# A change to a kernel

A Trainium2 kernel in raw Bass. Each change is traced through the code before it is run; then its result is given, and at the end why.

## The inputs

The reference program's inputs, by name, type and shape:

~~~text
x: float32 [32, 128, 128]
ctx_1024: float32 [32, 128, 128]
mask_Bx1xSxS2_ff0: float32 [32, 1, 128, 128]
mask_Bx1xSxS2_ik1: int32 [32, 1, 128, 128]
L0_xattn_wo_w: float32 [128, 128]
L0_xattn_wo_b: float32 [128]
L0_ffn_Wr: float32 [128, 8]
L0_ffn_br: float32 [8]
L0_ffn_W1: float32 [8, 128, 512]
L0_ffn_b1: float32 [8, 512]
L0_ffn_W2: float32 [8, 512, 128]
L0_ffn_b2: float32 [8, 128]
L1_xattn_wq: float32 [128, 128]
L1_xattn_wk: float32 [128, 128]
L1_xattn_wv: float32 [128, 128]
L1_xattn_wo: float32 [128, 128]
L1_xattn_bq: float32 [128]
L1_xattn_bk: float32 [128]
L1_xattn_bv: float32 [128]
L1_xattn_bo: float32 [128]
L1_ffn_clip_x: float32 [1]
L1_ffn_clip_down: float32 [1]
L1_ffn_w_gate: float32 [352, 128]
L1_ffn_w_up: float32 [352, 128]
L1_ffn_w_down: float32 [128, 352]
L2_xattn_Wq: float32 [128, 128]
L2_xattn_bq: float32 [128]
L2_xattn_Wk: float32 [128, 128]
L2_xattn_bk: float32 [128]
L2_xattn_Wv: float32 [128, 128]
L2_xattn_bv: float32 [128]
L2_xattn_Wo: float32 [128, 128]
L2_xattn_bo: float32 [128]
L2_ffn_slot_init: float32 [64, 128]
L2_ffn_slot_scale: float32 [64, 1]
L2_ffn_w1: float32 [64, 256]
L2_ffn_b1: float32 [64]
L2_ffn_w2: float32 [64, 64]
L2_ffn_b2: float32 [64]
L2_ffn_gru_wih: float32 [384, 128]
L2_ffn_gru_whh: float32 [384, 128]
L2_ffn_gru_bih: float32 [384]
L2_ffn_gru_bhh: float32 [384]
L2_ffn_wv: float32 [128, 128]
L2_ffn_bv: float32 [128]
L2_ffn_wo: float32 [128, 128]
L2_ffn_bo: float32 [128]
L2_ffn_tau: float32 [1]
L3_xattn_Wq: float32 [128, 1024]
L3_xattn_Wkv: float32 [128, 2048]
L3_xattn_Wout: float32 [1024, 128]
L3_xattn_bout: float32 [128]
L3_ffn_sw1: float32 [128, 256]
L3_ffn_sw2: float32 [128, 256]
L3_ffn_sw3: float32 [256, 128]
L3_ffn_ew1: float32 [8, 128, 256]
L3_ffn_ew2: float32 [8, 128, 256]
L3_ffn_ew3: float32 [8, 256, 128]
L3_ffn_rw: float32 [128, 8]
L3_ffn_rb: float32 [8]
~~~

## The kernel

This version passes the check below. Parts that the changes do not touch are left out, as marked.

~~~python
from contextlib import ExitStack
import concourse.bass as bass
import numpy as np
from concourse import mybir
F32 = mybir.dt.float32
BF16 = mybir.dt.bfloat16
F16 = mybir.dt.float16
I32 = mybir.dt.int32
ALU = mybir.AluOpType
ACT = mybir.ActivationFunctionType
AX = mybir.AxisListType.X
RMAX = bass.bass_isa.ReduceOp.max
P = 128
B, S, D = 32, 128, 128
G = 4
NG = B // G
T = G * S
H = 16
# ... lines 19 to 21 left out
BLK = 8
NU = G * H // BLK
E0, HID0 = 8, 512
C0 = HID0 // P
# ... lines 26 to 32 left out
EPS = 1e-5
MAGIC = 1.5 * 2.0 ** 23
# ... lines 35 to 41 stand in the diff
          ("wvs", 128), ("wos", 128), ("slot", 128), ("slot_scale", 1), ("rw3", E3),
          ("hm", 4), ("hms", 4), ("below", E0 * E0)]
# ... lines 44 to 54 stand in the diff
    for name, n in cols:
        out[name] = (at, n)
        at += n
# ... lines 58 to 67 stand in the diff
        def sem(name):
            return stack.enter_context(nc.semaphore(name))
        x_all = sb("x_all", [P, B, D])
        h_all = sb("h_all", [P, NG * NC1, T])
        big = sb("big", [P, max(BIG0, BIG3)])
# ... lines 73 to 81 left out
        ones = sb("ones", [P, P])
# ... lines 83 to 93 left out
        xm = sb("xm", [P, G, D])
        yTm = sb("yTm", [P, T])
# ... lines 96 to 99 left out
        yT = sb("yT", [P, T])
        qT = sb("qT", [P, T])
# ... lines 102 to 112 left out
        on = sb("on", [P, BLK, DH + 1])
# ... lines 114 to 117 left out
        ctxTl = oT
        hT = sb("hT", [P, 8, T])
# ... lines 120 to 126 stand in the diff
        def W(name, p=P):
            a, n = W_AT[name]
            return w[0:p, a:a + n]
# ... lines 130 to 132 left out
        def row_bcast(name, n):
            return R(name).unsqueeze(1).to_broadcast([P, n, R_AT[name][1]])
# ... lines 135 to 142 stand in the diff
        small_loaded = sem("small_loaded")
        large_loaded = sem("large_loaded")
        out_stored = sem("out_stored")
        setup_v = sem("setup_v")
        w_rounded = sem("w_rounded")
        w_turned = sem("w_turned")
        diag_ready = sem("diag_ready")
        scales_psum = sem("scales_psum")
# ... lines 151 to 156 stand in the diff
            counted.append(s)
            return s
        group_loaded = isem("group_loaded")
        group_loaded2 = isem("group_loaded2")
        mask_loaded = isem("mask_loaded")
        class Stream:
            def __init__(self, name, x, y, yT):
                self.x, self.y, self.yT = x, y, yT
                self.x_ready = isem(f"x_ready_{name}")
                self.ln_stats = isem(f"ln_stats_{name}")
                self.ln_mean = isem(f"ln_mean_{name}")
                self.ln_var = isem(f"ln_var_{name}")
                self.ln_rstd = isem(f"ln_rstd_{name}")
                self.y_ready = isem(f"y_ready_{name}")
                self.yT_psum = isem(f"yT_psum_{name}")
                self.yT_ready = isem(f"yT_ready_{name}")
                self.st = sb(f"st_{name}", [P, G, 6])
                self.mv = sb(f"mv_{name}", [P, G, 2])
# ... lines 175 to 181 stand in the diff
        x_kept = isem("x_kept")
        x_copied = isem("x_copied")
        down_psum = isem("down_psum")
        steps = isem("steps")
        router_steps = isem("router_steps")
        def attention_sems(n):
            names = ["q_psum", "k_psum", "v_psum", "q_col", "k_col", "v_row", "v_hi", "v_rest", "v_mid", "v_ready",
                     "q_ready", "scores", "masked", "maxed", "exps", "transposed", "p_hi", "p_lo", "pv",
                     "o_read", "o_recip", "normed", "oT_psum", "oT_ready", "out_psum", "bias_added",
                     "chunk_added"]
# ... lines 192 to 199 stand in the diff
                 "aT", "gates_psum", "rz_in", "rz", "n_in", "n", "new", "newT_psum", "newT", "val_psum", "val",
                 "oT_psum", "oT", "out_psum", "bias_added"]}
        def linker(v, semaphore):
            count = [0]
            def link(m):
                count[0] += 1
                m.then_inc(semaphore, 1)
                v.wait_ge(semaphore, count[0])
            return link
        def layernorm_stats_dve(v, f, n, x_number):
            if x_number:
                v.wait_ge(f.x_ready, x_number)
            for b in range(G):
                m = v.bn_stats(f.st[:, b, :], f.x[:, b, :])
            m.then_inc(f.ln_stats, 1)
            v.wait_ge(f.ln_stats, n)
            for b in range(G):
                m = v.bn_aggr(f.mv[:, b, :], f.st[:, b, :])
            m.then_inc(f.ln_mean, 1)
            v.wait_ge(f.ln_mean, n)
            v.tensor_scalar(f.ve[:, :], f.mv[:, :, 1], EPS, None, ALU.add).then_inc(f.ln_var, 1)
# ... lines 221 to 237 left out
        def copy_yT_act(a, f, n, bank, out):
            a.wait_ge(f.yT_psum, n)
            a.activation(out, ps[:, bank, :], ACT.Copy).then_inc(f.yT_ready, 1)
        def project_k_pe(pe, s, wk, of):
            pe.matmul(ps[:, 1, :], wk, of[:, :], start=True, stop=True).then_inc(s["k_psum"], 1)
        def project_q_pe(pe, s, f, n, wq):
            pe.wait_ge(f.yT_ready, n)
            pe.matmul(ps[:, 0, :], wq, f.yT[:, :], start=True, stop=True).then_inc(s["q_psum"], 1)
# ... lines 246 to 249 left out
        def attention_pe(pe, s, k_in, before_pv, between):
# ... lines 251 to 254 left out
            for t in range(NU + 2):
                if t < NU:
# ... lines 257 to 259 left out
                    for k in range(BLK):
                        j, a = divmod(k, 2)
                        at = 32 * (2 * c + a)
# ... lines 263 to 307 left out
        def keys_act(a, s, bk):
            a.wait_ge(s["k_psum"], 1)
            a.activation(kT[:, :], ps[:, 1, :], ACT.Identity, bias=bk).then_inc(s["k_col"], 1)
# ... lines 311 to 321 left out
        def queries_act(a, s, bq):
            a.wait_ge(s["q_psum"], 1)
            a.activation(qT[:, :], ps[:, 0, :], ACT.Identity, bias=bq).then_inc(s["q_col"], 1)
        def attention_act(a, s, v_src, between):
            for t in range(NU + 2):
# ... lines 327 to 335 left out
                if t < NU:
# ... lines 337 to 339 left out
                    for k in range(BLK):
                        m = a.activation(pb[:, u % 2, k * S:(k + 1) * S], src[:, k * S:(k + 1) * S], ACT.Exp,
                                         bias=nm[:, u % 2, k:k + 1])
# ... lines 343 to 349 left out
        def values_pool(g, s, v_src):
            heads = v_src[:, :, :].rearrange("p b (h d) -> p (b h) d", h=H)
            rest = r0[:, :, :].rearrange("p b (h d) -> p (b h) d", h=H)
# ... lines 353 to 414 left out
        def router_dve(v, link, bias):
            v.wait_ge(moe["logits"], 1)
# ... lines 417 to 424 left out
            link(v.tensor_tensor(cmp_b[:, :, :], cmp_b[:, :, :],
                                 W("below").unsqueeze(1).to_broadcast([P, G, E0 * E0]), ALU.mult))
            v.tensor_tensor(lg[:, :, :], lg[:, :, :], gs[:, 0:G].unsqueeze(2).to_broadcast([P, G, E0]),
# ... lines 428 to 434 stand in the diff
            link(v.tensor_reduce(gs[:, G:2 * G], gate[:, :, :], AX, ALU.add))
            link(v.reciprocal(gs[:, 2 * G:3 * G], gs[:, G:2 * G]))
            v.tensor_tensor(gate[:, :, :], gate[:, :, :], gs[:, 2 * G:3 * G].unsqueeze(2).to_broadcast([P, G, E0]),
                            ALU.mult).then_inc(moe["gates"], 1)
            v.wait_ge(moe["gates"], 1)
        def router_act(a):
            a.wait_ge(moe["shifted"], 1)
            a.activation(gate[:, :, :], lg[:, :, :], ACT.Exp).then_inc(moe["gate_exp"], 1)
        def expert_pe(pe, e, chunks, w_out):
            if e == 0:
                pe.wait_ge(moe["shifted"], 1)
            else:
                pe.wait_ge(moe["combined"], e)
            for b in range(G):
                for c in range(chunks):
                    m = pe.matmul(ps[:, 7, b * D:(b + 1) * D], hT[:, (e * chunks + c) % 8, b * S:(b + 1) * S],
                                  w_out[:, e, c, :], start=(c == 0), stop=(c == chunks - 1))
            m.then_inc(moe["expert"], 1)
        def combine_dve(v, e, gated):
            v.wait_ge(moe["expert"], e + 1)
            if e:
                v.wait_ge(moe["combined"], e)
            for b in range(G):
                m = v.scalar_tensor_tensor(xm[:, b, :], ps[:, 7, b * D:(b + 1) * D],
                                           gate[:, b, e:e + 1] if gated else 1.0, xm[:, b, :], ALU.mult, ALU.add)
            m.then_inc(moe["combined"], 1)
        HALF0, HALF1, OUTPUT = range(3)
        def item_order(n_experts):
            order = [HALF0, HALF1]
# ... lines 464 to 476 stand in the diff
                for n in table.get((place, t), ()):
                    work(n)
            return between
        def extended(between, extra):
            def both(place, t):
# ... lines 482 to 536 stand in the diff
                sp.dma_start(w[:, :], w_d).then_inc(small_loaded, 16)
                sp.dma_start(rows[:, :], r_d.partition_broadcast(P)).then_inc(small_loaded, 16)
                for k, src in enumerate((wg_d, wu_d)):
                    for c, (at, m) in enumerate(CH1):
# ... lines 541 to 547 stand in the diff
                g.memset(ones[:, :], 1.0)
# ... lines 549 to 552 left out
                g.memset(va[:, :, :, 0, DH:DH + 1], 1.0).then_inc(setup_g, 1)
# ... lines 554 to 559 stand in the diff
                v.tensor_copy(identb[:, :], ident).then_inc(w_rounded, 1)
# ... lines 561 to 597 left out
            def _(pe):
# ... lines 599 to 618 left out
                pe.matmul(ps[:, 4, 0:3 * D], hsT[:, :], W("whh"), start=True, stop=True).then_inc(slots_psum, 1)
            @block.scalar
            def _(a):
                a.wait_ge(small_loaded, 16 * n_small)
                a.activation(sc[:, 6:7], R("clip_x"), ACT.Sigmoid)
                a.activation(sc[:, 7:8], R("clip_down"), ACT.Sigmoid)
        first, last = counted[0].num, counted[-1].num
        assert [s.num for s in counted] == list(range(first, last + 1))
        def next_iteration():
            nc.gpsimd.sem_clear(range(first, last + 1))
            nc.all_engine_barrier()
        def mask0_add(v, out, scores, b):
            return v.tensor_tensor(out, scores, mask0[:, b, :].unsqueeze(1).to_broadcast([P, BLK, S]), ALU.add)
# ... lines 632 to 635 left out
        s1 = dict(att_b, has_mask=True, has_projections=True, k_there=(att_b["k_col"], 1))
# ... lines 637 to 639 left out
        def x_group(g):
            return x_all[:, bass.ds(g * G, G), :]
        A_START, A_STEPS0, A_MID, A_STEPS1, A_END = PLAN_A
        first0 = A_START
# ... lines 644 to 650 stand in the diff
                front.x = x_group(g0)
                experts.x = x_group(g0)
            if has_1:
# ... lines 654 to 666 stand in the diff
                    if has_0:
# ... lines 668 to 677 stand in the diff
                def _(pe):
                    def items(*numbers):
                        if has_m:
                            for n in numbers:
                                experts0_pe(pe, order0[n])
                    def late_yT():
                        if has_0:
                            pe.wait_ge(s0["masked"], NU)
                        transpose_y_pe(pe, late, 1, 0)
# ... lines 687 to 706 stand in the diff
                    if has_0:
                        attention_oT_pe(pe, s0)
                    def out_0(place, t):
                        if has_0 and (place, t) == (0, 0):
                            attention_out_pe(pe, s0, W("wo0"))
                    if has_1:
                        attention_pe(pe, s1, kT, (front.x_ready, 1) if has_0 else None,
                                     extended(beside(items, order0, first1, A_STEPS1, PE_PLACES), out_0))
# ... lines 715 to 732 stand in the diff
                    def items(*numbers):
# ... lines 734 to 758 stand in the diff
                    if has_1:
# ... lines 760 to 766 stand in the diff
                        copy_yT_act(a, experts, 1, 7, yTm[:, :])
                @block.gpsimd
# ... lines 769 to 776 stand in the diff
                        g.tensor_tensor(x_group(g1), x_group(g1), row_bcast("bo1", G), ALU.add)\
                            .then_inc(s1["bias_added"], 1)
                        if has_0:
                            g.wait_ge(front.x_ready, 1)
                        values_pool(g, s1, o)
                    if has_0:
                        layernorm_pool(g, experts, 1)
                    if has_1:
                        layernorm_pool(g, late, 2)
                @block.vector
                def _(v):
                    router_link = linker(v, router_steps)
                    link = linker(v, steps)
                    def items(*numbers):
                        if has_m:
                            for n in numbers:
                                experts0_dve(v, order0[n])
                    def late_mask():
                        v.wait_ge(mask_loaded, 16)
                        link(v.tensor_scalar(mask1[:, :, :], mask1i[:, :, :], 0.0, NEG, ALU.is_equal, ALU.mult))
                        v.tensor_scalar(mask1[:, :, :], mask1[:, :, :], 100.0, None, ALU.add)
                    def late_apply():
# ... lines 799 to 826 stand in the diff
                    if has_1:
# ... lines 828 to 830 left out
                    def out_0(place, t):
                        if has_0 and (place, t) == (3, 0):
# ... lines 833 to 836 left out
                            v.scalar_tensor_tensor(x_group(g0), r0[:, :, :], 0.0, x_group(g0), ALU.max, ALU.add)\
# ... lines 838 to 859 stand in the diff
                        v.tensor_tensor(x_group(g1), tiles(4), x_group(g1), ALU.add).then_inc(late.x_ready, 1)
                        layernorm_stats_dve(v, late, 2, 1)
                        layernorm_apply_dve(v, late, 2)
                        v.wait_ge(late.y_ready, 2)
# ... lines 864 to 894 left out
        with nc.Fori(0, NG // UNROLL_B) as i:
            with nc.Block() as block:
# ... lines 897 to 930 left out
                def _(v):
                    link = linker(v, steps)
# ... lines 933 to 1066 left out
        front.x, experts.x = xg, xm
# ... lines 1068 to 1085 left out
                    def items(*numbers):
                        if experts_too:
                            for n in numbers:
                                experts3_pe(pe, order3[n], alone)
# ... lines 1090 to 1262 left out
                    def items(*numbers):
                        if experts_too:
                            for n in numbers:
                                experts3_act(a, order3[n], alone)
# ... lines 1267 to 1371 left out
                    def items(*numbers):
                        if experts_too:
                            for n in numbers:
                                experts3_dve(v, order3[n], alone)
# ... lines 1376 to 1526 left out
def kernel(**inputs):
# ... lines 1528 to 1532 left out
    def pad(v):
        return np.concatenate([v, np.zeros((P - v.shape[0], v.shape[1]), v.dtype)], axis=0)
    h_of = np.arange(P) // DH % 4
    head = (h_of[:, None] == np.arange(4)[None, :]).astype(np.float32)
# ... lines 1537 to 1543 stand in the diff
        "bq2": col(a["L2_xattn_bq"]), "bk2": col(a["L2_xattn_bk"]),
# ... lines 1545 to 1547 left out
        "slot": np.tile(a["L2_ffn_slot_init"], (2, 1)), "slot_scale": np.tile(a["L2_ffn_slot_scale"], (2, 1)),
# ... lines 1549 to 1558 left out
    def down(v, chunks):
        return v.reshape(v.shape[0], chunks, P, v.shape[2]).transpose(2, 0, 1, 3).reshape(P, -1)
# ... lines 1561 to 1566 stand in the diff
    arrays = {
# ... lines 1568 to 1574 stand in the diff
        "wg": a["L1_ffn_w_gate"], "wu": a["L1_ffn_w_up"], "wd": a["L1_ffn_w_down"],
# ... lines 1576 to 1584 left out
~~~

## The check

Each version is built for the chip and then run in the instruction-level simulator with its race detector on. The run must end, and the outputs must be finite and agree with the reference within bounds. A version can fail by a data race, a semaphore race, a deadlock, NaN or inf, wrong values, a read of memory that it has not written, or a refusal by the build. The simulator fills memory that was never written with NaN and refuses most reads of bytes that still belong to an earlier tile. The race detector takes semaphore waits and drains, with what follows from them, as order. Queue order serves between TensorE's matmuls and transposes, except in the row-tile case below; on another engine it does not order a compute instruction's write after an earlier compute instruction's read, whatever the distance. It also counts as data races, when nothing orders them, two engines on one PSUM bank and 32-partition quadrant, reads included; two matmuls from different row tiles of one tiling mode into one bank and quadrant; and two Pool instructions in which different Q7 cores both read or both write the same 16 partitions, the cores being counted from each operand's start partition. A wait on an engine's compute instruction covers its earlier compute instructions. Most reads of SBUF or PSUM bytes last written under another tensor's name are refused, padding included.

## Change 1, to the kernel above

~~~diff
--- before.py
+++ after.py
@@ -35,7 +35,7 @@
 QMAX = 127.0
 NEG = -1.0e30
 PSCALE = 2.0 ** 14
-W_COLS = [("ident", 128), ("wo0", 128), ("wr0", E0), ("b1_0", E0 * C0), ("b2_0", 128),
+W_COLS = [("ident", 128), ("wo0", 128), ("wr0", E0), ("b2_0", 128),
           ("wq1", 128), ("wk1", 128), ("wv1", 128), ("wo1", 128), ("bq1", 1), ("bk1", 1),
           ("wq2", 128), ("wk2", 128), ("wv2", 128), ("wo2", 128), ("bq2", 1), ("bk2", 1),
           ("w1x", HR), ("w1m", HR), ("w2s", SLOTS), ("b1s", 1), ("wih", 3 * D), ("whh", 3 * D),
@@ -44,11 +44,11 @@
 R_COLS = [("br0", E0), ("wo_b0", D), ("bv1", D), ("bo1", D), ("bv2", D), ("bo2", D), ("b2s", SLOTS),
           ("bih", 3 * D), ("bhh", 3 * D), ("bvs", D), ("bos", D), ("bout3", D), ("rb3", E3),
           ("clip_x", 1), ("clip_down", 1), ("tau", 1)]
-PE_PLACES = (1, 2)
-ACT_PLACES = (1, 2)
-DVE_PLACES = (1, 2)
+PE_PLACES = (1, 2, 2)
+ACT_PLACES = (1, 2, 2)
+DVE_PLACES = (1, 2, 2)
 DVE_OUTPUT_PLACE = 3
-PLAN_A = (2, (2, 1, 2, 1, 1, 2, 1, 1), 1, (1, 2, 1, 1, 2, 1, 1, 1), 0)
+PLAN_A = (0, (0, 0, 0, 2, 3, 3, 3, 3), 2, (3, 3, 3, 3, 2, 3, 3, 2), 0)
 PLAN_C = (0, (2, 2, 2, 2, 2, 1, 2, 0, 1, 1))
 def places(cols):
     at, out = 0, {}
@@ -58,10 +58,21 @@
     return out, at
 W_AT, W_N = places(W_COLS)
 R_AT, R_N = places(R_COLS)
-BIG0 = 2 * E0 * HID0
+NT = 2 * T // P + E0 - 1
+NQ = (NT + 3) // 4
+NWS = 4
+WT0 = 2 * HID0 + C0
+TURN = NWS * WT0
+TURN_T = TURN + NT * D
+BACK = TURN_T + NT * D
+CONST = BACK + 2 * G * D
+RANK_CONST = P + 16 + 4
+GATE_T = CONST + RANK_CONST
+INDEX = GATE_T + T
+BIG0 = INDEX + 48
 BIG3 = 4 * IC3 * D + 3 * (E3 + 1) * HID3
 NE3 = E3 + 1
-def build(nc, x_d, ctx_d, ctxT_d, mask0_d, mask1_d, w_d, r_d, big0_d, big3_d, wg_d, wu_d, wd_d, out_d):
+def build(nc, x_d, ctx_d, ctxT_d, mask0_d, mask1_d, w_d, r_d, rank_d, we0_d, big3_d, wg_d, wu_d, wd_d, out_d):
     with ExitStack() as stack:
         def sb(name, shape, dt=F32):
             return stack.enter_context(nc.sbuf_tensor(name, shape, dt))
@@ -120,7 +131,8 @@
         lg = sb("lg", [P, G, E0])
         cmp_a = sb("cmp_a", [P, G, E0 * E0])
         cmp_b = sb("cmp_b", [P, G, E0 * E0])
-        sel = sb("sel", [P, G, E0])
+        sel_z = sb("sel_z", [P, G + 1, E0])
+        sel = sel_z[:, 0:G, :]
         gate = sb("gate", [P, G, E0])
         gs = sb("gs", [P, 4 * G])
         ps = stack.enter_context(nc.psum_tensor("ps", [P, 8, 512], F32))
@@ -135,8 +147,24 @@
         def tiles(k, n=D):
             return ps[:, k, 0:G * n].rearrange("p (b n) -> p b n", b=G)
         ident = W("ident")
-        w1_0 = big[:, 0:E0 * HID0].rearrange("p (e c m) -> p e c m", e=E0, c=C0)
-        w2_0 = big[:, E0 * HID0:BIG0].rearrange("p (e c m) -> p e c m", e=E0, c=C0)
+        ws0 = big[:, 0:NWS * WT0].rearrange("p (s n) -> p s n", s=NWS)
+        w1_0 = ws0[:, :, 0:HID0].rearrange("p s (c m) -> p s c m", c=C0)
+        w2_0 = ws0[:, :, HID0:2 * HID0].rearrange("p s (c m) -> p s c m", c=C0)
+        b1_0 = ws0[:, :, 2 * HID0:WT0]
+        xs = big[:, TURN:TURN_T].rearrange("p (t d) -> p t d", t=NT)
+        xsT = big[:, TURN_T:BACK]
+        yg = big[:, BACK:CONST].rearrange("p (k d) -> p k d", k=2 * G)
+        tri = big[:, CONST:CONST + P]
+        iota = big[0:1, CONST + P:CONST + P + NT]
+        fills = big[:, CONST + P + 16:CONST + P + 20]
+        gateT = big[0:E0, GATE_T:GATE_T + T]
+        idx = big[:, INDEX:INDEX + 8].bitcast(I32)
+        idx_late = big[:, INDEX + 8:INDEX + 16].bitcast(I32)
+        gab = big[:, INDEX + 16:INDEX + 24]
+        gab_late = big[:, INDEX + 24:INDEX + 32]
+        tile_e = big[0:1, INDEX + 32:INDEX + 32 + NT].bitcast(I32)
+        xs_d = nc.dram_tensor("sorted_in", (NT * P, D), F32).ap()
+        ys_d = nc.dram_tensor("sorted_out", (NT * P, D), F32).ap()
         q3_w, k3_w, v3_w, o3_w = (big[:, i * IC3 * D:(i + 1) * IC3 * D].rearrange("p (c m) -> p c m", c=IC3)
                                   for i in range(4))
         f3 = big[:, 4 * IC3 * D:BIG3].rearrange("p (w e c m) -> p w e c m", w=3, e=NE3, c=C3)
@@ -151,6 +179,7 @@
         slots_ready = sem("slots_ready")
         slots_psum = sem("slots_psum")
         setup_g = sem("setup_g")
+        sorted_zero = sem("sorted_zero")
         counted = []
         def isem(name):
             s = sem(name)
@@ -175,7 +204,6 @@
                 self.ve = sb(f"ve_{name}", [P, G])
                 self.rs = sb(f"rs_{name}", [P, G])
         front = Stream("front", xg, y, yT)
-        gateT = qT[0:E0, :]
         expert_y = hT[:, 7, :].rearrange("p (b d) -> p b d", b=G)
         experts = Stream("experts", xm, expert_y, yTm)
         late = Stream("late", None, y, yT)
@@ -192,8 +220,10 @@
             return {name: isem(f"{name}_{n}") for name in names}
         att_a = attention_sems("a")
         att_b = attention_sems("b")
+        weights_loaded = [isem(f"weights_loaded_{n}") for n in range(NWS)]
         moe = {name: isem(f"moe_{name}") for name in
-               ["logits", "logit_row", "shifted", "gate_exp", "gates", "gateT_psum", "gateT", "hid_psum",
+               ["sel", "rank", "index", "tiles", "scattered", "sorted_loaded", "xT_psum", "xT", "turned_back",
+                "stored", "gathered", "first_added", "b2_added", "logits", "logit_row", "shifted", "gate_exp", "gates", "gateT_psum", "gateT", "hid_psum",
                 "hid_act", "hid_dve", "expert", "combined", "b2_psum", "silu", "gated", "gate_psum"]}
         slot = {name: isem(f"slot_{name}") for name in
                 ["hid_psum", "hid", "logits", "shifted", "exps", "alpha", "in_psum", "in_ready", "wsum", "aT_psum",
@@ -428,7 +458,8 @@
                             ALU.subtract).then_inc(moe["shifted"], 1)
             link(v.tensor_tensor(cmp_a[:, :, :], cmp_a[:, :, :], cmp_b[:, :, :], ALU.add))
             link(v.tensor_reduce(sel[:, :, :], ca, AX, ALU.add))
-            link(v.tensor_scalar(sel[:, :, :], sel[:, :, :], 2.0, None, ALU.is_lt))
+            v.tensor_scalar(sel[:, :, :], sel[:, :, :], 2.0, None, ALU.is_lt).then_inc(moe["sel"], 1)
+            v.wait_ge(moe["sel"], 1)
         def router_gates_dve(v, link):
             v.wait_ge(moe["gate_exp"], 1)
             link(v.tensor_tensor(gate[:, :, :], gate[:, :, :], sel[:, :, :], ALU.mult))
@@ -464,13 +495,40 @@
             for e in range(n_experts - 1):
                 order += [3 * (e + 1) + HALF0, 3 * e + OUTPUT, 3 * (e + 1) + HALF1]
             return order + [3 * (n_experts - 1) + OUTPUT]
-        order0, order3 = item_order(E0), item_order(NE3)
+        order3 = item_order(NE3)
+        def sorted_order():
+            order = []
+            for t in range(NT + 2):
+                if t < NT and t % 4 == 0:
+                    order.insert(max(0, len(order) - 2), ("turn", t // 4))
+                if t < NT:
+                    order.append(("hidden", t))
+                if t >= 2:
+                    order.append(("output", t - 2))
+                    if (t - 2) % 4 == 3 or t - 2 == NT - 1:
+                        order.append(("back", (t - 2) // 4))
+            return order
+        order0 = sorted_order()
+        bank0, bank0_before, last_in_bank = {}, {}, {}
+        for item in order0:
+            if item[0] in ("turn", "hidden"):
+                bank0[item] = 5 + len(bank0) % 2
+                bank0_before[item] = last_in_bank.get(bank0[item])
+                last_in_bank[bank0[item]] = item
+        hidden_there, hidden_in = {}, {5: 0, 6: 0}
+        for kind, n in order0:
+            if kind == "hidden":
+                bank = bank0[kind, n]
+                hidden_in[bank] += 1
+                hidden_there[n] = (moe["hid_act" if bank == 5 else "hid_dve"], hidden_in[bank])
+        def quad(q):
+            return 4 * q, min(4 * q + 4, NT)
         def beside(work, order, first, counts, places, output_place=None):
             table, n = {}, first
             for t, count in enumerate(counts):
                 at = 0
                 for i in range(count):
-                    at = max(at, output_place if order[n] % 3 == OUTPUT and output_place is not None else places[i])
+                    at = max(at, output_place if output_place is not None and order[n] % 3 == OUTPUT else places[i])
                     table.setdefault((at, t), []).append(n)
                     n += 1
             def between(place, t):
@@ -482,55 +540,161 @@
                 extra(place, t)
                 between(place, t)
             return both
-        def experts0_pe(pe, n):
-            e, kind = divmod(n, 3)
-            if kind == OUTPUT:
-                pe.wait_ge(moe["hid_act"], 2 * (e + 1))
-                pe.wait_ge(moe["hid_dve"], 2 * (e + 1))
-                expert_pe(pe, e, C0, w2_0)
-                return
-            for c in (2 * kind, 2 * kind + 1):
-                k = e * C0 + c
-                if k >= 2:
-                    pe.wait_ge(moe["hid_act" if k % 2 == 0 else "hid_dve"], k // 2)
-                pe.matmul(ps[:, 5 + k % 2, :], w1_0[:, e, c, :], yTm[:, :], start=True, stop=True)\
-                    .then_inc(moe["hid_psum"], 1)
-        def experts0_act(a, n):
-            e, kind = divmod(n, 3)
-            if kind != OUTPUT:
-                k = e * C0 + 2 * kind
-                a.wait_ge(moe["hid_psum"], k + 1)
-                if k >= 8:
-                    a.wait_ge(moe["expert"], (k - 8) // C0 + 1)
-                a.activation(hT[:, k % 8, :], ps[:, 5, :], ACT.Relu, bias=W("b1_0")[:, k:k + 1])\
-                    .then_inc(moe["hid_act"], 1)
-        def experts0_dve(v, n):
-            e, kind = divmod(n, 3)
-            if kind == OUTPUT:
-                combine_dve(v, e, True)
-                return
-            k = e * C0 + 2 * kind + 1
-            v.wait_ge(moe["hid_psum"], k + 1)
-            if k >= 8:
-                v.wait_ge(moe["expert"], (k - 8) // C0 + 1)
-            v.tensor_scalar(hT[:, k % 8, :], ps[:, 6, :], W("b1_0")[:, k:k + 1], 0.0, ALU.add, ALU.max)\
-                .then_inc(moe["hid_dve"], 1)
+        def experts0_pe(pe, item):
+            kind, n = item
+            if kind in ("turn", "hidden"):
+                before = bank0_before[item]
+                if before is None:
+                    pe.wait_ge(*((moe["gateT"], 1) if bank0[item] == 5 else (moe["b2_added"], 1)))
+                elif before[0] == "turn":
+                    pe.wait_ge(moe["xT"], before[1] + 1)
+                else:
+                    pe.wait_ge(*hidden_there[before[1]])
+            if kind == "turn":
+                first, end = quad(n)
+                if n == 0:
+                    pe.wait_ge(moe["sorted_loaded"], 16)
+                for t in range(first, end):
+                    m = pe.transpose(ps[:, bank0[item], (t - first) * P:(t - first + 1) * P], xs[:, t, :], ident)
+                m.then_inc(moe["xT_psum"], 1)
+            elif kind == "hidden":
+                pe.wait_ge(moe["xT"], n // 4 + 1)
+                pe.wait_ge(weights_loaded[n % NWS], 16 * (n // NWS + 1))
+                for c in range(C0):
+                    m = pe.matmul(ps[:, bank0[item], c * P:(c + 1) * P], w1_0[:, n % NWS, c, :],
+                                  xsT[:, n * P:(n + 1) * P], start=True, stop=True)
+                m.then_inc(moe["hid_psum"], 1)
+            elif kind == "output":
+                pe.wait_ge(*hidden_there[n])
+                if n % 4 == 0 and n:
+                    pe.wait_ge(moe["turned_back"], n // 4)
+                for c in range(C0):
+                    m = pe.matmul(ps[:, 7, (n % 4) * D:(n % 4 + 1) * D], hT[:, n % 4, c * P:(c + 1) * P],
+                                  w2_0[:, n % NWS, c, :], start=(c == 0), stop=(c == C0 - 1))
+                m.then_inc(moe["expert"], 1)
+        def experts0_act(a, item):
+            kind, n = item
+            if kind == "turn":
+                first, end = quad(n)
+                a.wait_ge(moe["xT_psum"], n + 1)
+                a.activation(xsT[:, first * P:end * P], ps[:, bank0[item], 0:(end - first) * P], ACT.Copy)\
+                    .then_inc(moe["xT"], 1)
+            elif kind == "hidden" and bank0[item] == 5:
+                a.wait_ge(moe["hid_psum"], n + 1)
+                if n >= 4:
+                    a.wait_ge(moe["expert"], n - 3)
+                for c in range(C0):
+                    m = a.activation(hT[:, n % 4, c * P:(c + 1) * P], ps[:, bank0[item], c * P:(c + 1) * P], ACT.Relu,
+                                     bias=b1_0[:, n % NWS, c:c + 1])
+                m.then_inc(moe["hid_act"], 1)
+            elif kind == "back":
+                first, end = quad(n)
+                a.wait_ge(moe["expert"], end)
+                a.activation(xs[:, first:end, :].rearrange("p t d -> p (t d)"), ps[:, 7, 0:(end - first) * D], ACT.Copy)\
+                    .then_inc(moe["turned_back"], 1)
+        def experts0_dve(v, item):
+            kind, n = item
+            if kind == "hidden" and bank0[item] == 6:
+                v.wait_ge(moe["hid_psum"], n + 1)
+                if n >= 4:
+                    v.wait_ge(moe["expert"], n - 3)
+                for c in range(C0):
+                    m = v.tensor_scalar(hT[:, n % 4, c * P:(c + 1) * P], ps[:, bank0[item], c * P:(c + 1) * P],
+                                        b1_0[:, n % NWS, c:c + 1], 0.0, ALU.add, ALU.max)
+                m.then_inc(moe["hid_dve"], 1)
+        def rank_pe(pe):
+            pe.wait_ge(moe["sel"], 1)
+            pe.matmul(ps[:, 7, 0:(G + 1) * E0], tri, sel_z[:, :, :].rearrange("p b e -> p (b e)"), start=True, stop=False)
+            for b in range(G):
+                m = pe.matmul(ps[:, 7, (b + 1) * E0:(G + 1) * E0].rearrange("p (b e) -> p b e", e=E0), ones[:, :],
+                              sel_z[:, b:b + 1, :].to_broadcast([P, G - b, E0]), start=False, stop=(b == G - 1))
+            m.then_inc(moe["rank"], 1)
+        def rank_dve(v, link):
+            filled = cmp_a[:, 0, 0:4 * E0].rearrange("p (e j) -> p e j", e=E0)
+            n_tiles = cmp_a[:, 0, 32:40]
+            before = cmp_a[:, 0, 40:48]
+            after = cmp_a[:, 0, 48:56]
+            product = cmp_a[:, 1, :].rearrange("p (e f) -> p e f", e=E0)
+            pos = cmp_a[:, 2, 0:G * E0].rearrange("p (b e) -> p b e", b=G)
+            part = cmp_a[:, 2, 32:64].rearrange("p (b e) -> p b e", b=G)
+            later = cmp_a[:, 3, 0:G]
+            both = cmp_a[:, 3, G:2 * G]
+            n_before = cmp_a[0:1, 3, 16:16 + NT]
+            compared = cmp_b[0:1, 0:2, :].rearrange("p a n -> p (a n)")[:, 0:NT * E0].rearrange("p (t e) -> p t e", t=NT)
+            is_later = cmp_b[:, 2, 0:G * E0].rearrange("p (b e) -> p b e", b=G)
+            rest = cmp_b[:, 3, 0:G * E0].rearrange("p (b e) -> p b e", b=G)
+            total = ps[:, 7, G * E0:(G + 1) * E0]
+            v.wait_ge(moe["rank"], 1)
+            link(v.tensor_tensor(filled, total.unsqueeze(2).to_broadcast([P, E0, 4]),
+                                 fills.unsqueeze(1).to_broadcast([P, E0, 4]), ALU.is_gt))
+            link(v.tensor_reduce(n_tiles, filled, AX, ALU.add))
+            link(v.tensor_tensor(product, n_tiles.unsqueeze(1).to_broadcast([P, E0, E0]),
+                                 W("below").rearrange("p (e f) -> p e f", e=E0), ALU.mult))
+            link(v.tensor_reduce(before, product, AX, ALU.add))
+            link(v.scalar_tensor_tensor(pos, before.unsqueeze(1).to_broadcast([P, G, E0]), float(P),
+                                        ps[:, 7, 0:G * E0].rearrange("p (b e) -> p b e", b=G), ALU.mult, ALU.add))
+            link(v.tensor_tensor(pos, pos, sel, ALU.mult))
+            v.tensor_reduce(both, pos, AX, ALU.add)
+            link(v.tensor_reduce(later, pos, AX, ALU.max))
+            v.tensor_tensor(idx[:, 0:G], both, later, ALU.subtract)
+            v.tensor_copy(idx[:, G:2 * G], later).then_inc(moe["index"], 1)
+            link(v.tensor_tensor(after, before, n_tiles, ALU.add))
+            link(v.tensor_tensor(compared, iota.unsqueeze(2).to_broadcast([1, NT, E0]),
+                                 after[0:1, :].unsqueeze(1).to_broadcast([1, NT, E0]), ALU.is_ge))
+            link(v.tensor_reduce(n_before, compared, AX, ALU.add))
+            v.tensor_scalar(tile_e, n_before, float(E0 - 1), None, ALU.min).then_inc(moe["tiles"], 1)
+            link(v.tensor_tensor(is_later, pos, later.unsqueeze(2).to_broadcast([P, G, E0]), ALU.is_equal))
+            link(v.tensor_tensor(part, gate[:, :, :], is_later, ALU.mult))
+            v.tensor_reduce(gab[:, G:2 * G], part, AX, ALU.add)
+            link(v.tensor_tensor(rest, gate[:, :, :], part, ALU.subtract))
+            link(v.tensor_reduce(gab[:, 0:G], rest, AX, ALU.add))
         def gates_pe(pe):
-            pe.wait_ge(moe["hid_act"], 2 * E0)
+            pe.wait_ge(moe["gates"], 1)
             for b in range(G):
                 m = pe.transpose(ps[0:E0, 5, b * S:(b + 1) * S], gate[:, b, :], ident)
             m.then_inc(moe["gateT_psum"], 1)
         def gates_dve(v):
             v.wait_ge(moe["gateT_psum"], 1)
-            v.tensor_copy(gateT[:, :], ps[0:E0, 5, :]).then_inc(moe["gateT"], 1)
+            v.tensor_copy(gateT, ps[0:E0, 5, :]).then_inc(moe["gateT"], 1)
         def biases_pe(pe):
             pe.wait_ge(moe["gateT"], 1)
-            pe.wait_ge(moe["hid_dve"], 2 * E0)
             for b in range(G):
                 m = pe.matmul(ps[:, 6, b * D:(b + 1) * D], gateT[:, b * S:(b + 1) * S], W("b2_0", E0),
                               start=True, stop=True)
             m.then_inc(moe["b2_psum"], 1)
-        n_small, n_large = 9, 2
+        def scatter_pool(g):
+            g.wait_ge(moe["index"], 1)
+            for k in range(2 * G):
+                g.indirect_dma_start(xs_d, bass.IndirectOffsetOnAxis(ap=idx[:, k:k + 1], axis=0),
+                                     expert_y[:, k % G, :], None).then_inc(moe["scattered"], 16)
+        def gather_pool(g):
+            for k in range(2 * G):
+                g.indirect_dma_start(yg[:, k, :], None, ys_d,
+                                     bass.IndirectOffsetOnAxis(ap=idx_late[:, k:k + 1], axis=0))\
+                    .then_inc(moe["gathered"], 16)
+        def sorted_sp(sp, gathers):
+            def load(t):
+                e = sp.value_load(tile_e[:, t:t + 1], min_val=0, max_val=E0 - 1)
+                sp.dma_start(ws0[:, t % NWS, :], we0_d[bass.ds(e, 1), :, :].rearrange("e p n -> p (e n)"))\
+                    .then_inc(weights_loaded[t % NWS], 16)
+            sp.wait_ge(moe["tiles"], 1)
+            for t in range(NWS):
+                load(t)
+            sp.wait_ge(moe["scattered"], 16 * 2 * G)
+            sp.dma_start(xs[:, :, :], xs_d.rearrange("(t p) d -> p t d", p=P)).then_inc(moe["sorted_loaded"], 16)
+            if gathers:
+                sp.wait_ge(moe["gathered"], 16 * 2 * G)
+            for t in range(NT):
+                if t + NWS < NT:
+                    sp.wait_ge(moe["expert"], t + 1)
+                    load(t + NWS)
+                if t % 4 == 3 or t == NT - 1:
+                    first, end = quad(t // 4)
+                    sp.wait_ge(moe["turned_back"], t // 4 + 1)
+                    sp.dma_start(ys_d.rearrange("(t p) d -> p t d", p=P)[:, first:end, :], xs[:, first:end, :])\
+                        .then_inc(moe["stored"], 16)
+            sp.wait_ge(moe["stored"], 16 * NQ)
+        n_small, n_large = 9, 3
         with nc.Block() as block:
             @block.sync
             def _(sp):
@@ -541,7 +705,9 @@
                         sp.dma_start(hT[0:m, 3 * k + c, 0:D], src[at:at + m, :]).then_inc(small_loaded, 16)
                 sp.dma_start(hT[:, 6, 0:FF1], wd_d).then_inc(small_loaded, 16)
                 sp.dma_start(x_all[:, :, :], x_d.rearrange("b s d -> s b d")).then_inc(large_loaded, 16)
-                sp.dma_start(big[:, 0:BIG0], big0_d).then_inc(large_loaded, 16)
+                sp.dma_start(big[:, CONST:CONST + RANK_CONST], rank_d).then_inc(large_loaded, 16)
+                sp.wait_ge(sorted_zero, 1)
+                sp.dma_start(xs_d.rearrange("(t p) d -> p t d", p=P), xs[:, :, :]).then_inc(large_loaded, 16)
                 sp.wait_ge(large_loaded, 16 * n_large)
             @block.gpsimd
             def _(g):
@@ -554,6 +720,8 @@
             @block.vector
             def _(v):
                 link = linker(v, setup_v)
+                v.memset(sel_z[:, :, :], 0.0)
+                v.memset(xs[:, :, :], 0.0).then_inc(sorted_zero, 1)
                 v.memset(gsc[:, :], 0.0)
                 v.memset(usc[:, :], 0.0)
                 v.wait_ge(small_loaded, 16 * n_small)
@@ -644,7 +812,7 @@
         first_mid = first0 + sum(A_STEPS0)
         first1 = first_mid + A_MID
         first_end = first1 + sum(A_STEPS1)
-        assert first_end + A_END == 3 * E0 and A_START >= 2
+        assert first_end + A_END == len(order0)
         def iteration_a(g0, gm, g1):
             has_0, has_m, has_1 = g0 is not None, gm is not None, g1 is not None
             if has_0:
@@ -654,13 +822,12 @@
                 late.x = x_group(g1)
             def in_attention(table):
                 def extra(place, t):
-                    if has_1 and (place, t) in table:
+                    if (place, t) in table:
                         table[(place, t)]()
                 return extra
             def without_attention(table):
-                if has_1:
-                    for key in table:
-                        table[key]()
+                for key in table:
+                    table[key]()
             with nc.Block() as block:
                 @block.sync
                 def _(sp):
@@ -668,10 +835,14 @@
                         sp.dma_start(ctxT[:, :], ctxT_d[:, bass.ds(g0 * T, T)]).then_inc(group_loaded, 16)
                         sp.dma_start(ctx[:, :, :], ctx_rows[:, bass.ds(g0 * G, G), :]).then_inc(group_loaded, 16)
                         sp.dma_start(mask0[:, :, :], mask0_rows[:, bass.ds(g0 * G, G), :]).then_inc(group_loaded, 16)
-                        sp.wait_ge(group_loaded, 48)
                     if has_1:
                         sp.dma_start(mask1i[:, :, :], mask1_rows[:, bass.ds(g1 * G, G), :]).then_inc(mask_loaded, 16)
                         sp.dma_start(ctxTl[:, :], ctxT_d[:, bass.ds(g1 * T, T)]).then_inc(group_loaded2, 16)
+                    if has_m:
+                        sorted_sp(sp, has_1)
+                    if has_0:
+                        sp.wait_ge(group_loaded, 48)
+                    if has_1:
                         sp.wait_ge(group_loaded2, 16)
                         sp.wait_ge(mask_loaded, 16)
                 @block.tensor
@@ -687,20 +858,25 @@
                     def late_k():
                         pe.wait_ge(group_loaded2, 16)
                         project_k_pe(pe, s1, W("wk1"), ctxTl)
-                    late_work = {(1, NU): late_yT, (2, NU): late_k,
-                                 (1, NU + 1): lambda: project_q_pe(pe, s1, late, 1, W("wq1"))}
+                    late_work = {}
+                    if has_m:
+                        late_work.update({(0, 0): lambda: gates_pe(pe), (0, 1): lambda: biases_pe(pe)})
+                    if has_1:
+                        late_work.update({(1, NU): late_yT, (2, NU): late_k,
+                                          (1, NU + 1): lambda: project_q_pe(pe, s1, late, 1, W("wq1"))})
                     if has_m:
                         router_pe(pe, W("wr0"))
-                    items(0)
                     if has_0:
                         transpose_y_pe(pe, front, 1, 4)
-                    items(*range(1, first0))
+                    if has_m:
+                        rank_pe(pe)
+                    items(*range(first0))
                     if has_0:
                         attention_pe(pe, s0, ctxT, (front.yT_ready, 1),
                                      extended(beside(items, order0, first0, A_STEPS0, PE_PLACES), in_attention(late_work)))
                     else:
+                        without_attention(late_work)
                         items(*range(first0, first_mid))
-                        without_attention(late_work)
                     if has_1:
                         project_v_pe(pe, s1, W("wv1"), ctxTl)
                     items(*range(first_mid, first1))
@@ -715,18 +891,13 @@
                     else:
                         out_0(0, 0)
                         items(*range(first1, first_end))
-                    items(*range(first_end, 3 * E0))
-                    if has_m:
-                        gates_pe(pe)
+                    items(*range(first_end, len(order0)))
                     if has_1:
                         attention_oT_pe(pe, s1)
-                    if has_m:
-                        biases_pe(pe)
-                    if has_1:
                         attention_out_pe(pe, s1, W("wo1"))
                     if has_0:
                         if has_m:
-                            pe.wait_ge(moe["combined"], E0)
+                            pe.wait_ge(moe["turned_back"], NQ)
                         transpose_y_pe(pe, experts, 1, 7)
                 @block.scalar
                 def _(a):
@@ -734,25 +905,23 @@
                         if has_m:
                             for n in numbers:
                                 experts0_act(a, order0[n])
-                    late_work = {(2, NU): lambda: copy_yT_act(a, late, 1, 0, yT[:, :]),
-                                 (0, NU + 1): lambda: keys_act(a, s1, W("bk1")),
-                                 (2, NU + 1): lambda: queries_act(a, s1, W("bq1"))}
-                    if has_m:
-                        a.activation(xm[:, :, :], x_group(gm), ACT.Copy).then_inc(experts.x_ready, 1)
-                    items(0)
+                    late_work = {}
+                    if has_1:
+                        late_work.update({(2, NU): lambda: copy_yT_act(a, late, 1, 0, yT[:, :]),
+                                          (0, NU + 1): lambda: keys_act(a, s1, W("bk1")),
+                                          (2, NU + 1): lambda: queries_act(a, s1, W("bq1"))})
                     if has_0:
                         copy_yT_act(a, front, 1, 4, qT[:, :])
-                    items(1)
                     if has_m:
                         router_act(a)
-                    items(*range(2, first0))
+                    items(*range(first0))
                     if has_0:
                         a.wait_ge(group_loaded, 48)
                         attention_act(a, s0, ctx, extended(beside(items, order0, first0, A_STEPS0, ACT_PLACES),
                                                            in_attention(late_work)))
                     else:
+                        without_attention(late_work)
                         items(*range(first0, first_mid))
-                        without_attention(late_work)
                     items(*range(first_mid, first1))
                     if has_0:
                         attention_out_act(a, s0)
@@ -760,7 +929,7 @@
                         attention_act(a, s1, o, beside(items, order0, first1, A_STEPS1, ACT_PLACES))
                     else:
                         items(*range(first1, first_end))
-                    items(*range(first_end, 3 * E0))
+                    items(*range(first_end, len(order0)))
                     if has_1:
                         attention_out_act(a, s1)
                     if has_0:
@@ -769,8 +938,13 @@
                 def _(g):
                     if has_0:
                         layernorm_pool(g, front, 1)
+                    if has_1:
+                        gather_pool(g)
+                    if has_0:
                         g.wait_ge(group_loaded, 48)
                         values_pool(g, s0, ctx)
+                    if has_m:
+                        scatter_pool(g)
                     if has_1:
                         layernorm_pool(g, late, 1)
                         g.wait_ge(late.y_ready, 1)
@@ -799,28 +973,49 @@
                         if has_0:
                             v.wait_ge(front.yT_psum, 1)
                         layernorm_apply_dve(v, late, 1)
-                    late_work = {(3, NU - 4): late_mask, (3, NU - 3): lambda: layernorm_stats_dve(v, late, 1, 0),
-                                 (3, NU - 2): late_apply}
+                    def gather_added():
+                        v.wait_ge(moe["gathered"], 16 * 2 * G)
+                        for b in range(G):
+                            m = v.scalar_tensor_tensor(x_group(g1)[:, b, :], yg[:, b, :], gab_late[:, b:b + 1],
+                                                       x_group(g1)[:, b, :], ALU.mult, ALU.add)
+                        m.then_inc(moe["first_added"], 1)
+                        v.wait_ge(moe["first_added"], 1)
+                        for b in range(G):
+                            m = v.scalar_tensor_tensor(x_group(g1)[:, b, :], yg[:, G + b, :], gab_late[:, G + b:G + b + 1],
+                                                       x_group(g1)[:, b, :], ALU.mult, ALU.add)
+                        m.then_inc(moe["combined"], 1)
+                        v.wait_ge(moe["combined"], 1)
+                    def ranks():
+                        rank_dve(v, router_link)
+                        gates_dve(v)
+                    def biases():
+                        v.wait_ge(moe["b2_psum"], 1)
+                        v.tensor_tensor(x_group(gm), tiles(6), x_group(gm), ALU.add).then_inc(moe["b2_added"], 1)
+                    late_work = {}
+                    if has_m:
+                        late_work.update({(1, 0): ranks, (1, 1): biases})
+                    if has_1:
+                        late_work.update({(3, NU - 5): late_mask, (3, NU - 4): gather_added,
+                                          (3, NU - 3): lambda: layernorm_stats_dve(v, late, 1, 0),
+                                          (3, NU - 2): late_apply})
                     if has_0:
                         layernorm_stats_dve(v, front, 1, 0)
                         layernorm_apply_dve(v, front, 1)
-                    items(0, 1)
                     if has_m:
-                        v.wait_ge(experts.x_ready, 1)
                         router_dve(v, router_link, "br0")
                     if has_0:
                         queries_dve(v, s0, front.yT_ready, 1, W("hm"))
                     if has_m:
                         router_gates_dve(v, router_link)
-                    items(*range(2, first0))
+                    items(*range(first0))
                     if has_0:
                         v.wait_ge(group_loaded, 48)
                         attention_dve(v, s0, mask0_add, False, extended(
-                            beside(items, order0, first0, A_STEPS0, DVE_PLACES, DVE_OUTPUT_PLACE),
+                            beside(items, order0, first0, A_STEPS0, DVE_PLACES),
                             in_attention(late_work)))
                     else:
+                        without_attention(late_work)
                         items(*range(first0, first_mid))
-                        without_attention(late_work)
                     if has_1:
                         queries_dve(v, s1, s1["q_col"], 1, W("hms"))
                     items(*range(first_mid, first1))
@@ -838,22 +1033,23 @@
                                 .then_inc(front.x_ready, 1)
                     if has_1:
                         attention_dve(v, s1, mask1_clip, True,
-                                      extended(beside(items, order0, first1, A_STEPS1, DVE_PLACES, DVE_OUTPUT_PLACE), out_0))
+                                      extended(beside(items, order0, first1, A_STEPS1, DVE_PLACES), out_0))
                     else:
                         out_0(3, 0)
                         items(*range(first1, first_end))
-                    items(*range(first_end, 3 * E0))
+                    items(*range(first_end, len(order0)))
                     if has_0:
                         v.wait_ge(front.x_ready, 1)
                         layernorm_stats_dve(v, experts, 1, 0)
                     if has_m:
-                        gates_dve(v)
+                        v.wait_ge(moe["scattered"], 16 * 2 * G)
                     if has_0:
                         layernorm_apply_dve(v, experts, 1)
                     if has_m:
-                        v.wait_ge(moe["b2_psum"], 1)
-                        v.wait_ge(moe["combined"], E0)
-                        v.tensor_tensor(x_group(gm), tiles(6), xm[:, :, :], ALU.add)
+                        if has_1:
+                            v.wait_ge(moe["combined"], 1)
+                        v.tensor_copy(idx_late, idx)
+                        v.tensor_copy(gab_late, gab)
                     if has_1:
                         v.wait_ge(s1["bias_added"], 1)
                         v.wait_ge(s1["out_psum"], 1)
@@ -1537,7 +1733,7 @@
     below = np.tile((np.arange(E0)[None, :] < np.arange(E0)[:, None]).astype(np.float32).reshape(1, -1), (P, 1))
     parts = {
         "ident": np.eye(P, dtype=np.float32), "wo0": a["L0_xattn_wo_w"].T, "wr0": a["L0_ffn_Wr"],
-        "b1_0": a["L0_ffn_b1"].reshape(E0 * C0, P).T, "b2_0": pad(a["L0_ffn_b2"]),
+        "b2_0": pad(a["L0_ffn_b2"]),
         "wq1": a["L1_xattn_wq"].T, "wk1": a["L1_xattn_wk"].T, "wv1": a["L1_xattn_wv"].T, "wo1": a["L1_xattn_wo"].T,
         "bq1": col(a["L1_xattn_bq"]), "bk1": col(a["L1_xattn_bk"]),
         "wq2": a["L2_xattn_Wq"], "wk2": a["L2_xattn_Wk"], "wv2": a["L2_xattn_Wv"], "wo2": a["L2_xattn_Wo"],
@@ -1561,6 +1757,7 @@
     def across(v):
         return v.transpose(1, 0, 2).reshape(P, -1)
     inner = IC3 * P
+    steps = np.concatenate([np.arange(16), P * np.arange(4)]).astype(np.float32)
     e_in1 = np.concatenate([a["L3_ffn_ew1"], a["L3_ffn_sw1"][None]])
     e_in2 = np.concatenate([a["L3_ffn_ew2"], a["L3_ffn_sw2"][None]])
     e_out = np.concatenate([a["L3_ffn_ew3"], a["L3_ffn_sw3"][None]])
@@ -1568,7 +1765,9 @@
         "x": a["x"], "ctx": a["ctx_1024"], "ctxT": a["ctx_1024"].reshape(B * S, D).T,
         "mask0": a["mask_Bx1xSxS2_ff0"].reshape(B, S, S), "mask1": a["mask_Bx1xSxS2_ik1"].reshape(B, S, S),
         "w": pack(parts, W_COLS, P), "rows": pack(rows, R_COLS, 1).reshape(-1),
-        "big0": np.concatenate([across(a["L0_ffn_W1"]), down(a["L0_ffn_W2"], C0)], axis=1),
+        "rank": np.concatenate([np.triu(np.ones((P, P), np.float32), 1), np.tile(steps, (P, 1))], axis=1),
+        "we0": np.concatenate([a["L0_ffn_W1"], a["L0_ffn_W2"].reshape(E0, C0, P, D).transpose(0, 2, 1, 3)
+                               .reshape(E0, P, -1), a["L0_ffn_b1"].reshape(E0, C0, P).transpose(0, 2, 1)], axis=2),
         "big3": np.concatenate([a["L3_xattn_Wq"], a["L3_xattn_Wkv"][:, :inner], a["L3_xattn_Wkv"][:, inner:],
                                 down(a["L3_xattn_Wout"][None], IC3), across(e_in1), across(e_in2),
                                 down(e_out, C3)], axis=1),
~~~

### Trace

1. Hunks in order.
- `W_COLS` drops `b1_0`. The place tuples gain a third entry and `PLAN_A` changes.
- `big` is laid out again: weight ring, xs, xsT, yg, constants, gateT, indices. `build` takes `rank_d` and `we0_d`.
- `sel` becomes a view of `sel_z`. DRAM `sorted_in` and `sorted_out` are new, as are `sorted_zero`, `weights_loaded` and the `moe` names.
- `sorted_order` replaces `order0` and sets banks 5/6. The experts0 functions, `rank_pe`, `rank_dve`, `scatter_pool`, `gather_pool` and `sorted_sp` are new or rewritten.
- Setup loads constants, zeroes xs and sends it to `xs_d`; `n_large` is 3.
- `iteration_a` is rewired on every engine. Host arrays `rank` and `we0` replace `big0`.

2. Layout. NT = 8+7 = 15, NQ = 4, WT0 = 1028. TURN = 4112, TURN_T = 6032, BACK = 7952, CONST = 8976, GATE_T = 9124, INDEX = 9636, BIG0 = 9684. `tile_e` ends at INDEX+47. No region overlaps another. BIG0 grows by 1492 floats (5,968 bytes); whether `max(BIG0, BIG3)` grows rests on left-out IC3 and HID3, so no total can be formed. The semaphore total is not formed here.

3. Host shapes. `we0` joins [8,128,512], [8,128,512] and [8,128,4], which is 1028 columns and matches `ws0[:, t % NWS, :]`. `rank` has 128+16+4 = 148 columns, which is `RANK_CONST`. Argument order matches `build`. Three large loads are issued (x, rank, the zeroes), so `16 * n_large` = 48 is met; the third waits on `sorted_zero`, which the xs memset increments.

4. Order and plan. The order is T0 H0 H1 H2 O0 T1 H3 O1 H4 O2 H5 O3 B0 H6 O4 T2 H7 O5 H8 O6 H9 O7 B1 H10 O8 T3 H11 O9 H12 O10 H13 O11 B2 H14 O12 O13 O14 B3, 38 items. PLAN_A gives 0+14+2+22+0 = 38, so the assert holds. Counts reach 3 and the place tuples have three entries. `order[n] % 3` on a tuple is never evaluated, since both order0 DVE calls drop `DVE_OUTPUT_PLACE`.

5. Banks 5 and 6. T0 takes 5, H0 6, H1 5, H2 6, T1 5, H3 6, and later T2 takes 6 and T3 5. Does each write wait for the bank's last reader? T0 waits on `gateT`, after DVE's read of bank 5; H0 waits on `b2_added`, after the read of bank 6. H8 follows T2 and waits `xT` >= 3; T2 follows H5 and waits on its `hid_dve` count; H14 follows H12 on `hid_act`. Turns are always read by ScalarE, so `xT` is the right counter for them even in bank 6.

6. Bank 7. `rank_pe` waits `sel`, which follows the `shifted` instruction. O0 waits for H0's `hid_dve`, and that DVE instruction comes after `rank_dve` at (1,0), so the rank reads are done. O4 waits `turned_back` >= 1, O8 >= 2, O12 >= 3. Each output group runs its four chunks consecutively, so a later `start` clears only bits of finished groups in the bank. The final experts transpose waits `turned_back` NQ.

7. Rank accumulation. The first matmul writes 40 columns with start. For b=0, columns 8..39 receive four copies of batch 0's count; for b=3, columns 32..39 receive one. Widths are 32−8b on both sides. Bits set by the first matmul make the rest accumulate, which is the Trainium skill's PSUM rule for `has_written`. `sel_z[:, G, :]` is zeroed at setup, so the last group holds totals.

8. Rank arithmetic. `triu(...,1)` gives an exclusive rank. Four fills count up to 512 rows. `before` sums `f<e`. The two selected positions of a token lie in different experts; the later is at least 128, so `is_later` cannot match a masked zero. `both - later` gives the first position, 0 included. Total tiles are at most 15, and spare tiles are clamped to expert 7. Values stay far below 2^24. `product` (row 1), `pos` and `part` (row 2), `later` and `n_before` (row 3) do not collide; `compared` needs 120 of 128 elements. Each dependent read comes after a `link`.

9. Weight ring. SP loads 0..3, then load t+4 after `expert` >= t+1. O_t waits for H_t, so w1, w2 and b1 of that slot have all been read. Each slot has one load in flight, so the count 16·(n//4+1) has one meaning. Can SP starve PE? H8 needs load 8, hence `expert` >= 5 (O4, item 14) and `turned_back` >= 1 (B0, item 12); H8 is item 18. H12 (item 28) needs O8 (24) and B1 (22). No cycle.

10. Steps across engines. Second attention, t=2: B1, H10, O8; O8 at PE place 2 waits for B1 at ScalarE place 1, which waits for O7 from t=1. At t=5 B2 at ScalarE place 2 waits for O11 at PE place 2. At t=6 O12 needs B2 from t=5 and O13 needs H13 from t=5. At t=3 of the first attention, H0 at PE place 2 needs T0 at ScalarE place 1. The placement of `between` inside the attention functions is left out; the printed lines show no backward wait.

11. Gates and biases. PE (0,0) waits `gates`, incremented before DVE's attention. DVE (1,0) does the ranks and then waits `gateT_psum` from PE (0,0). PE (0,1) waits `gateT`; DVE (1,1) waits `b2_psum`. Without a first attention, dictionary order gives the same sequence.

12. Scatter. The indices were finished under `index`, whose increment is on the last of the two writes. Rows are unique across the eight DMAs, so no destination row is named twice. SP loads xs after the full 128, and DVE waits the full 128 before `layernorm_apply_dve` rewrites `expert_y`. The Trainium skill's DMA page says only the full count proves landing; the waits use full counts. How the detector bounds an indirect destination is not stated; by actual rows there is no overlap. `layernorm_pool` is left out; if it wrote `expert_y` directly this wait would not cover it.

13. Gather. `ys_d` was stored in the previous iteration, and SP ended it with `stored` >= 64. The new stores wait for `gathered` >= 128, closing the overwrite. `idx_late` and `gab_late` are rewritten only after `combined`, which follows `gathered` and the reads of `gab_late`. All 15 tiles of `ys_d` are stored, so nothing unwritten is gathered. `x_group(g1)` is updated twice with `first_added` between, then `combined` precedes the late statistics.

14. xs reuse. B_q overwrites xs tiles that T_q transposed; ScalarE had waited `xT_psum` for that. Stores wait `turned_back`, and SP waits for all stores before the block ends. hT slots are n%4 and never touch slot 7; slot reuse waits `expert` >= n−3.

15. Removed waits. The xm copy and its `x_ready` wait disappear together; `experts.x` is `x_group(g0)` and the statistics use x_number 0. The old `combined`/E0 waits are all replaced. `yTm` is rewritten after `yT_psum`, later on PE than the router's reads.

16. Weighing. No certain fault appears. The riskiest new access is the write of `ys_d` beside gathers of the previous group, closed by `sp.wait_ge(moe["gathered"], 16 * 2 * G)`. What stays open is the detector's view of eight unordered scatters, the left-out attention placements and the resource totals. The forecast is a pass, with a data race as the likeliest alternative.

Verdict before the run: it passes the check (chance of passing: 75 in 100).

### Result

The version failed with a semaphore race.

~~~text
SemaphoreRace: Pool (I-4228) drains, which waits for semaphore $206 moe_scattered to reach 256, the software DGE's count for the DMAs it queued on it, but the semaphore is at 128 after being decremented or cleared without a dma_reset: on hardware Pool is still waiting (dma_reset the semaphore before clearing it).
~~~

## Trying a fix

The message says that a Pool drain expects `moe_scattered` at 256 while it stands at 128. `scatter_pool` queues 2 * G = 8 indirect DMAs of 16 each, so one group brings 128. `moe["scattered"]` comes from `isem`, hence `next_iteration` clears it with `nc.gpsimd.sem_clear(range(first, last + 1))`. The semaphore restarts at 0, but the software DGE keeps its own count: after the second group that is 256 against 128. The line of the change that sets this off is `.then_inc(moe["scattered"], 16)` on a Pool DMA; `gather_pool` has the same slip with `moe["gathered"]`. A repair can reset the DGE's counts together with each clear. `next_iteration` is the place, since its range holds both semaphores and the waits for 128 stay valid.

~~~diff
--- before.py
+++ after.py
@@ -794,4 +794,5 @@
         assert [s.num for s in counted] == list(range(first, last + 1))
         def next_iteration():
+            nc.gpsimd.dma_reset(range(first, last + 1))
             nc.gpsimd.sem_clear(range(first, last + 1))
             nc.all_engine_barrier()
~~~

With the reset before the clear, both the DGE's count and the semaphore start each iteration at 0, so the drain expects 128 and finds 128; the gathers are covered alike. No semaphore or memory is added. The new risk is the form of the call, which no printed line shows, and its reach over semaphores of other queues. The early stop may also hide a data race in the later scatters, gathers or stores. A pass is somewhat likelier than not. Chance of passing: 66 in 100.

The patched version passed the check.

The pass confirms that a reset beside each clear removes the stale count, so the patch cures the fault; it was not run on a chip. It adds no wait in the printed lines and takes back no part of the change; whether the reset itself waits is not printed. Its range takes in every counted semaphore, though the new Pool DMAs use only two of them. That the gathers alone would have failed is not shown.

## Why change 1 failed

The rule comes from the message: a semaphore that Pool's DMAs increment needs a `dma_reset` before it is cleared and then used by them again. Before the change, the printed loads of `iteration_a` went through `sp.dma_start`, so the bare clear met no software DGE count on those lines. On a chip, by the message, Pool "is still waiting", a hang; no chip run bears on it.

The trace in hindsight. No step visited `next_iteration`. Steps 12 and 13 followed `moe["scattered"]` and `moe["gathered"]` through their counts of 128 and stopped there. That a clear returns a Pool DMA's semaphore to a usable state was assumed without checking.

The printed code had the chain: `counted.append(s)` in `isem`, the `moe` list, the `g.indirect_dma_start` increments, and a `sem_clear` with no `dma_reset` before it. Tracing a second use would have shown the semaphore starting again from 0. That the DGE's count does not restart with it had to be known from the checker. The patched version passed with one line added there.

Step 16 was wrong that no certain fault appears, and wrong in its forecast of a pass. Its list of what stays open leaves out the clear, and its alternative, a data race, was not what failed.

To carry over. When a change puts DMAs issued from GpSimd on a semaphore that is cleared between iterations, follow that semaphore through the clear into its second use. Check that a `dma_reset` precedes the clear.
